# A change to a kernel

A Trainium2 kernel in Tile for eight cores. Each change is traced through the code before it is run; then its result is given, and at the end why.

## The inputs

From the reference program:

~~~python
kernel_name = 'mk_xattn_seq_d1_seqx_r4_edb9d5'
~~~

The reference program's inputs, by name, type and shape, before any split over the cores:

~~~text
x: bfloat16 [8, 256, 256]
ctx_1024: bfloat16 [8, 256, 256]
mask_BxSxS2_fk0: bfloat16 [8, 256, 256]
L0_xattn_Wq: bfloat16 [256, 256]
L0_xattn_bq: bfloat16 [256]
L0_xattn_Wk: bfloat16 [256, 256]
L0_xattn_bk: bfloat16 [256]
L0_xattn_Wv: bfloat16 [256, 256]
L0_xattn_bv: bfloat16 [256]
L0_xattn_Wo: bfloat16 [256, 256]
L0_xattn_bo: bfloat16 [256]
L0_xattn_Wg: bfloat16 [256, 256]
L0_xattn_bg: bfloat16 [256]
L0_xattn_W1: bfloat16 [1024, 256]
L0_xattn_b1: bfloat16 [1024]
L0_xattn_W2: bfloat16 [256, 1024]
L0_xattn_b2: bfloat16 [256]
L0_xattn_g1: bfloat16 [256]
L0_xattn_be1: bfloat16 [256]
L0_xattn_g2: bfloat16 [256]
L0_xattn_be2: bfloat16 [256]
~~~

## The kernel

This version passes the check below.

~~~python
from contextlib import ExitStack
import concourse.bass as bass
import concourse.tile as tile
from concourse import mybir
from concourse.masks import make_identity
from concourse.libnrt import CoreAddress, get_dma_mask_from_physical
from concourse.replica_groups import logical_to_physical_core_id
F32 = mybir.dt.float32
BF = mybir.dt.bfloat16
ACT = mybir.ActivationFunctionType
ALU = mybir.AluOpType
ENG = mybir.EngineType
PFX = "L0_xattn_"
GROUPS = [list(range(8))]
LOW, MIN_RC, MAX_RC = 1.0e-34, 1.0e-34, 1.0e33
SHIFT = -74.0
def mask_to_rank0(rank):
    return get_dma_mask_from_physical(logical_to_physical_core_id(rank, 0), logical_to_physical_core_id(0, 0))
def input_shard_spec():
    b = (("core_a", "core_b", "hbm"), None, None)
    return {"x": b, "ctx_1024": b, "mask_BxSxS2_fk0": b}
def kernel(tc, ins, outs):
    nc = tc.nc
    out = outs[0]
    W = {k: ins[PFX + k] for k in ("Wq", "bq", "Wk", "bk", "Wv", "bv", "Wo", "bo", "Wg", "bg", "W1", "b1", "W2", "b2", "g1", "be1", "g2", "be2")}
    with ExitStack() as st:
        cp = st.enter_context(tc.sbuf_pool(name="const", bufs=1))
        wk = st.enter_context(tc.sbuf_pool(name="work", bufs=2))
        pp = st.enter_context(tc.sbuf_pool(name="pexp", bufs=4))
        ps = st.enter_context(tc.psum_pool(name="ps", bufs=1))
        res = cp.tile([128, 2, 256], BF, name="res")
        with tc.manual_schedule(engines={ENG.Pool, ENG.PE, ENG.Activation, ENG.DVE}):
            last, good, redo = compute(nc, tc, ins, W, cp, wk, pp, ps, res)
        tc.hold_ready_signals(GROUPS, behind=last.ins)
        res2 = cp.tile([128, 2, 256], BF, name="res2")
        ok = nc.values_load(good[0:1, 0:1], min_val=0, max_val=1)
        with tc.If(ok < 1):
            redo(res2)
        fine = nc.values_load(good[0:1, 0:1], engines=(ENG.Pool, ENG.SP), min_val=0, max_val=1)
        with tc.If(fine < 1):
            nc.sync.dma_start(out=res[:], in_=res2[:])
        every = [cp.tile([128, 8, 256], BF, name=f"every{s}") for s in range(2)]
        n_inc = sum(bin(mask_to_rank0(r)).count("1") for r in range(1, 8))
        with tc.collective(replica_groups=GROUPS, shared_outs=[e[:] for e in every], sems=2) as cc:
            for s in range(2):
                for arm in tc.SwitchCoreId([ENG.Pool, ENG.SP], n=512):
                    rank = arm.logical % 8
                    if rank == 0:
                        if s == 0:
                            cc.wait_entry_barrier(synchronizes=[e[:] for e in every])
                        nc.sync.dma_start(out=out[0, s * 128:(s + 1) * 128, :], in_=res[:, s, :])
                        cc.wait_inc(cc.sems[s], n_inc, acquire=[every[s][:]])
                        nc.sync.dma_start(out=out[1:8, s * 128:(s + 1) * 128, :].rearrange("b p d -> p b d"), in_=every[s][:, 1:8, :])
                    else:
                        base = arm.logical - rank
                        tp = logical_to_physical_core_id(base, arm.node_id_4)
                        tgt = CoreAddress.from_physical(tp)
                        cc.remote_dma(every[s][:, rank, :], res[:, s, :], remote_sem=cc.sems[s], pid=tgt.pnc, routing_id=tgt.rid,
                                      dma_engine_mask=get_dma_mask_from_physical(arm.pa.phys, tp))
def compute(nc, tc, ins, W, cp, wk, pp, ps, res):
    V, A, P, T = nc.vector, nc.scalar, nc.gpsimd, nc.tensor
    mm = T.matmul
    x_sb = cp.tile([128, 2, 256], BF, name="x_sb")
    nc.sync.dma_start(out=x_sb[:, 0, :], in_=ins["x"][0, :128, :])
    A.dma_start(out=x_sb[:, 1, :], in_=ins["x"][0, 128:, :])
    m_sb = cp.tile([128, 2, 256], BF, name="m_sb")
    nc.sync.dma_start(out=m_sb[:], in_=ins["mask_BxSxS2_fk0"][0].rearrange("(s p) t -> p s t", p=128))
    A.preload_act_table_set("natural_log_exp_and_others")
    WT = {}
    for n, src, kk, oo in (("Wq", W["Wq"][:, :], 2, 256), ("Wk", W["Wk"][:, :], 2, 256), ("Wv", W["Wv"][:, :], 2, 256), ("Wo", W["Wo"][:, :], 2, 256),
                           ("ctx", ins["ctx_1024"][0], 2, 256), ("Wg", W["Wg"][:, :], 2, 256), ("W1", W["W1"][:, :], 2, 1024), ("W2", W["W2"][:, :], 8, 256)):
        WT[n] = cp.tile([128, kk, oo], BF, name=n + "T")
        nc.sync.dma_start_transpose(out=WT[n][:], in_=src)
    count = [0]
    def bank(i, shape, dt, name):
        count[0] += 1
        return ps.tile(shape, dt, name=f"{name}_{count[0]}", offset=2048 * i)
    z = cp.tile([128, 128], BF, name="z")
    V.memset(z[:], 0.0)
    def keep_busy(n, b=0, w=4):
        wps = bank(b, [128, w, 128], F32, "wps")
        for _ in range(n):
            mm(wps[:], lhsT=z[:], rhs=z[:, None, :].to_broadcast([128, w, 128]), start=True, stop=True)
    keep_busy(6)
    keep_busy(1, 0, 2)
    par = [cp.tile([6 - 2 * g, 128], BF, name=f"par{g}") for g in range(2)]
    bt = cp.tile([128, 1792], BF, name="bt")
    V.memset(bt[:], 0.0)
    BO = {"bv": 0, "bo": 256, "b2": 512, "b1": 768}
    rows = {"g1": (0, 0), "be1": (0, 2), "bq": (0, 4), "g2": (1, 0), "be2": (1, 2)}
    def load_par(n):
        g, r = rows[n]
        P.dma_start(out=par[g][r:r + 2, :], in_=W[n][:].rearrange("(k p) -> k p", p=128))
    def load_bias(n):
        P.dma_start(out=bt[0:1, BO[n]:BO[n] + W[n].shape[0]], in_=W[n][:].rearrange("(o d) -> o d", o=1))
    for n in ("g1", "be1", "bq"):
        load_par(n)
    ident = cp.tile([128, 128], BF, name="ident")
    iot = cp.tile([128, 8], mybir.dt.int32, name="iot")
    P.iota(iot[:], pattern=[[-16, 8]], base=0, channel_multiplier=1)
    make_identity(nc, ident[:])
    va = cp.tile([128, 2, 16, 17], BF, name="va")
    low = cp.tile([128, 16, 17], BF, name="low")
    big = cp.tile([128, 128], BF, name="big")
    pmx = [cp.tile([128, 4, 128], BF, name=f"pmx{i}") for i in range(2)]
    def pool_loads(names):
        for n in names:
            if n == "bg":
                P.dma_start(out=bt[1:2, 256:512], in_=W["bg"][:].rearrange("(o d) -> o d", o=1))
            elif n in rows:
                load_par(n)
            else:
                load_bias(n)
    def pool_constants():
        P.memset(va[:, :, :, 16:17], 1.0)
        P.memset(low[:], 0.0)
        P.memset(low[0:1, :, 16:17], LOW)
        P.tensor_copy(pmx[0][:], pm[:, 0:4, None].to_broadcast([128, 4, 128]))
        P.tensor_scalar(big[:], ident[:], 4.0e9, None, op0=ALU.mult)
    pool_loads(("bv",))
    pm = cp.tile([128, 8], F32, name="pm")
    ge = cp.tile([128, 8], F32, name="ge")
    V.tensor_scalar(ge[:], iot[:], 0, None, op0=ALU.is_ge)
    V.tensor_scalar(pm[:], iot[:], 15, None, op0=ALU.is_le)
    V.tensor_tensor(pm[:], pm[:], ge[:], op=ALU.mult)
    c_neg1e9 = cp.tile([128, 1], F32, name="c_neg1e9")
    V.memset(c_neg1e9[:], -1.0e9)
    c_eps = cp.tile([128, 1], F32, name="c_eps")
    V.memset(c_eps[:], 1e-5)
    c_mhalf = cp.tile([128, 1], F32, name="c_mhalf")
    V.memset(c_mhalf[:], -0.5)
    ones = cp.tile([128, 128], BF, name="ones")
    V.memset(ones[:], 1.0)
    A.activation(pmx[1][:], pm[:, 4:8, None].to_broadcast([128, 4, 128]), ACT.Identity)
    sel2 = cp.tile([128, 128], BF, name="sel2")
    def bias(ps, n):
        mm(ps, lhsT=sel2[:], rhs=bt[:, BO[n]:BO[n] + 256], start=True, stop=False)
    def biasT(ps, n, o, first):
        mm(ps, lhsT=bt[:, BO[n] + o:BO[n] + o + 128], rhs=sel2[:, :ps.shape[-1]], start=first, stop=False)
    mv = cp.tile([128, 2, 2], F32, name="mv1")
    st1 = cp.tile([128, 2, 6], F32, name="st1")
    rstd1 = cp.tile([128, 2, 1], F32, name="rstd1")
    def ln1_stats(s):
        V.bn_stats(st1[:, s, :], x_sb[:, s, :])
    def ln1_aggr(s):
        V.bn_aggr(mv[:, s, :], st1[:, s, :])
        A.activation(rstd1[:, s, :], mv[:, s, 1:2], ACT.Ln, bias=c_eps[:], scale=1.0)
        A.activation(rstd1[:, s, :], rstd1[:, s, :], ACT.Exp, scale=-0.5)
    mneg = cp.tile([128, 2, 256], BF, name="mneg")
    ln1_stats(0)
    V.tensor_scalar(sel2[:], iot[:, 0:1].to_broadcast([128, 128]), 1, None, op0=ALU.is_le)
    ln1_aggr(0)
    ln1_stats(1)
    ln1_aggr(1)
    V.tensor_scalar(mneg[:], m_sb[:], -1.0, None, op0=ALU.add)
    pool_loads(("bo", "bg", "g2", "be2", "b1", "b2"))
    pool_constants()
    wT = cp.tile([128, 2, 256], BF, name="wT")
    mT_ps = bank(4, [128, 2, 256], BF, "mT_ps")
    for q in range(2):
        for t in range(2):
            T.transpose(mT_ps[:, t, q * 128:(q + 1) * 128], m_sb[:, q, t * 128:(t + 1) * 128], ident[:])
    w0 = cp.tile([128, 2], BF, name="w0")
    prm = [cp.tile([128, 6 - 2 * g], F32, name=f"prm{g}") for g in range(2)]
    pps = [None, None]
    def tr_prm(g):
        n = par[g].shape[0]
        pps[g] = bank(5 - g, [128, n], BF, "pps")
        T.transpose(pps[g][:], par[g][:], ident[:n, :n])
    def make_prm(g):
        V.tensor_copy(prm[g][:], pps[g][:])
    def col(n, i):
        g, r = rows[n]
        return prm[g][:, r + i:r + i + 1]
    tr_prm(0)
    keep_busy(1, 0, 2)
    xh = cp.tile([128, 2, 256], BF, name="xh")
    psT = [[bank(6 - 4 * s + k, [128, 128], BF, "psT") for k in range(2)] for s in range(2)]
    xnT = cp.tile([128, 2, 256], BF, name="xnT")
    qT = cp.tile([128, 2, 256], BF, name="qT")
    kT = cp.tile([128, 2, 256], BF, name="kT")
    qm = cp.tile([128, 2, 16, 128], BF, name="qm")
    def ln1(s):
        V.tensor_scalar(xh[:, s, :], x_sb[:, s, :], mv[:, s, 0:1], rstd1[:, s, :], op0=ALU.subtract, op1=ALU.mult)
        for k in range(2):
            T.transpose(psT[s][k][:], xh[:, s, k * 128:(k + 1) * 128], ident[:])
    def ln1_evac(s):
        A.activation(xnT[:, 0, s * 128:(s + 1) * 128], psT[s][0][:], ACT.Identity, bias=col("be1", 0), scale=col("g1", 0))
        V.tensor_scalar(xnT[:, 1, s * 128:(s + 1) * 128], psT[s][1][:], col("g1", 1), col("be1", 1), op0=ALU.mult, op1=ALU.add)
    def proj(o, n, m, ss=slice(0, 256)):
        for k in range(2):
            mm(o, lhsT=WT[n][:, k, m * 128:(m + 1) * 128], rhs=xnT[:, k, ss], start=(k == 0), stop=(k == 1))
    ln1(0)
    A.activation(wT[:, :, 0:128], mT_ps[:, :, 0:128], ACT.Exp, bias=c_neg1e9[:], scale=1.0e9)
    make_prm(0)
    zs = bank(0, [128, 1], F32, "zs")
    xs = bank(1, [128, 2], F32, "xs")
    rz = cp.tile([128, 1], F32, name="rz")
    g1z = cp.tile([128, 2], F32, name="g1z")
    xm = cp.tile([128, 2], BF, name="xm")
    ln1(1)
    V.tensor_scalar(w0[:], wT[:, :, 0], 1.0e-6, None, op0=ALU.max)
    for t in range(2):
        mm(zs[:], lhsT=ones[:], rhs=w0[:, t:t + 1], start=(t == 0), stop=(t == 1))
    for k in range(2):
        for t in range(2):
            mm(xs[:, k:k + 1], lhsT=xh[:, t, k * 128:(k + 1) * 128], rhs=w0[:, t:t + 1], start=(t == 0), stop=(t == 1))
    ln1_evac(0)
    V.reciprocal(rz[:], zs[:])
    ln1_evac(1)
    A.activation(wT[:, :, 128:256], mT_ps[:, :, 128:256], ACT.Exp, bias=c_neg1e9[:], scale=1.0e9)
    V.tensor_scalar(g1z[:], prm[0][:, 0:2], rz[:], -1.0, op0=ALU.mult, op1=ALU.mult)
    V.tensor_tensor(g1z[:], xs[:], g1z[:], op=ALU.mult)
    V.tensor_tensor(xm[:], g1z[:], prm[0][:, 2:4], op=ALU.subtract)
    q00 = bank(0, [128, 128], F32, "q")
    q01 = bank(6, [128, 128], F32, "q")
    q1 = bank(7, [128, 256], F32, "q")
    k0 = bank(1, [128, 256], F32, "k")
    k1 = bank(4, [128, 256], F32, "k")
    km = bank(5, [128, 2], F32, "km")
    proj(q00[:], "Wq", 0, slice(0, 128))
    for h in range(0, 4, 2):
        V.scalar_tensor_tensor(qm[:, 0, h:h + 2, :], q00[:, None, :].to_broadcast([128, 2, 128]), col("bq", 0),
                               pm[:, h:h + 2, None].to_broadcast([128, 2, 128]), op0=ALU.add, op1=ALU.mult)
    proj(k0[:], "Wk", 0)
    for m2 in range(2):
        for k in range(2):
            mm(km[:, m2:m2 + 1], lhsT=WT["Wk"][:, k, m2 * 128:(m2 + 1) * 128], rhs=xm[:, k:k + 1], start=(k == 0), stop=(k == 1))
    proj(q01[:], "Wq", 0, slice(128, 256))
    proj(q1[:], "Wq", 1)
    proj(k1[:], "Wk", 1)
    vps = bank(5, [128, 2, 256], F32, "v_")
    def make_v(t):
        bias(vps[:, t, :], "bv")
        for k in range(2):
            mm(vps[:, t, :], lhsT=xnT[:, k, t * 128:(t + 1) * 128], rhs=WT["Wv"][:, k, :], start=False, stop=(k == 1))
    def make_qm(s, h, n, eng=V):
        return eng.tensor_tensor(qm[:, s, h:h + n, :], qT[:, h // 8, None, s * 128:(s + 1) * 128].to_broadcast([128, n, 128]), pmx[h % 8 // 4][:, :n, :], op=ALU.mult)
    nkm = cp.tile([128, 2], F32, name="nkm")
    A.activation(nkm[:], km[:], ACT.Identity)
    A.activation(kT[:, 0, :], k0[:], ACT.Identity, bias=nkm[:, 0:1], scale=1.0)
    A.activation(qT[:, 0, 0:128], q00[:], ACT.Identity, bias=col("bq", 0), scale=1.0)
    A.activation(qT[:, 0, 128:256], q01[:], ACT.Identity, bias=col("bq", 0), scale=1.0)
    V.tensor_scalar(qT[:, 1, :], q1[:], col("bq", 1), None, op0=ALU.add)
    scs, pvs, pw = {}, {}, {}
    ON_PE = (7,)
    def scores(c):
        s, c4 = c // 4, c % 4
        m = c4 // 2
        scs[c] = bank(2 * (c % 2), [128, 2, 512], F32, "sc")
        for t in range(2):
            o = scs[c][:, t, :].rearrange("p (h s) -> p h s", h=4)
            tt = slice(t * 128, (t + 1) * 128)
            if c == 0:
                continue
            mm(o, lhsT=kT[:, m, tt], rhs=qm[:, s, 4 * c4:4 * c4 + 4, :], start=True, stop=(c not in ON_PE))
            if c in ON_PE:
                mm(o, lhsT=mneg[:, s, tt], rhs=big[:, None, :].to_broadcast([128, 4, 128]), start=False, stop=True)
        if c == 0:
            for t in range(2):
                for h in range(0, 4, 2):
                    o = scs[c][:, t, :].rearrange("p (h s) -> p h s", h=4)
                    mm(o[:, h:h + 2, :], lhsT=kT[:, 0, t * 128:(t + 1) * 128], rhs=qm[:, 0, h:h + 2, :], start=True, stop=True)
    def expo(c):
        pw[c] = pp.tile([128, 2, 4, 128], BF, name="p")
        for ts in ((0, 2),) if c in range(1, 7) else ((0, 1), (1, 2)):
            A.activation(pw[c][:, ts[0]:ts[1]].rearrange("p t h s -> p t (h s)"), scs[c][:, ts[0]:ts[1], :], ACT.Exp, bias=SHIFT, scale=0.25)
    def mul(c):
        s = c // 4
        if c in ON_PE:
            return
        w = pp.tile([128, 2, 4, 128], BF, name="pw")
        V.tensor_tensor(w[:], pw[c][:], wT[:, :, None, s * 128:(s + 1) * 128].to_broadcast([128, 2, 4, 128]), op=ALU.mult)
        pw[c] = w
    def pv0(s):
        pvs[s] = bank(6 + s, [128, 16, 17], F32, "pv")
        mm(pvs[s][:], lhsT=sel2[:], rhs=low[:], start=True, stop=False)
    def pvm(c):
        s, c4 = c // 4, c % 4
        for j in range(4):
            h = 4 * c4 + j
            for t in range(2):
                mm(pvs[s][:, h, :], lhsT=pw[c][:, t, j, :], rhs=va[:, t, h, :], start=False, stop=(c4 == 3 and j == 3 and t == 1))
    X = [{}, {}]
    def pre(s, half):
        ss = slice(s * 128, (s + 1) * 128)
        if half == 0:
            X[s]["pr"] = bank(4 + s, [128, 256], F32, "pr")
            bias(X[s]["pr"][:], "bo")
            mm(X[s]["pr"][:], lhsT=ident[:], rhs=x_sb[:, s, :], start=False, stop=False)
        else:
            for k in range(2):
                mm(X[s]["pr"][:], lhsT=WT["ctx"][:, k, ss], rhs=WT["Wg"][:, k, :], start=False, stop=False)
    def norm(s):
        o = X[s]["o"] = wk.tile([128, 16, 16], BF, name="o")
        rc = wk.tile([128, 16, 1], F32, name="rc")
        V.reciprocal(rc[:], pvs[s][:, :, 16:17])
        X[s]["rc"] = rc
        V.tensor_tensor(o[:], pvs[s][:, :, 0:16], rc[:].to_broadcast([128, 16, 16]), op=ALU.mult)
    def oT(s):
        oT_ps = X[s]["oT_ps"] = bank(6, [128, 2, 128], BF, "oT_ps")
        of = X[s]["o"][:].rearrange("p h d -> p (h d)")
        for k in range(2):
            T.transpose(oT_ps[:, k, :], of[:, k * 128:(k + 1) * 128], ident[:])
    def oT_evac(s):
        t = X[s]["oT"] = wk.tile([128, 2, 128], BF, name="oT")
        V.tensor_copy(t[:], X[s]["oT_ps"][:])
    def wo(s):
        for k in range(2):
            mm(X[s]["pr"][:], lhsT=X[s]["oT"][:, k, :], rhs=WT["Wo"][:, k, :], start=False, stop=(k == 1))
    def stats(s):
        st6 = wk.tile([128, 6], F32, name="st6")
        V.bn_stats(st6[:], X[s]["pr"][:])
        X[s]["mv"] = wk.tile([128, 2], F32, name="mv2")
        V.bn_aggr(X[s]["mv"][:], st6[:])
    def rstd(s):
        r = X[s]["rstd"] = wk.tile([128, 1], F32, name="rstd")
        if s == 0:
            P.tensor_tensor(r[:], X[s]["mv"][:, 1:2], c_eps[:], op=ALU.add)
            P.tensor_tensor(r[:], r[:], c_mhalf[:], op=ALU.pow)
        else:
            A.activation(r[:], X[s]["mv"][:, 1:2], ACT.Ln, bias=c_eps[:], scale=1.0)
            A.activation(r[:], r[:], ACT.Exp, scale=-0.5)
    def t2(s):
        t = X[s]["t2"] = wk.tile([128, 256], F32, name="t2")
        A.activation(t[:], X[s]["pr"][:], ACT.Identity)
    def t2h(s):
        t = X[s]["t2h"] = wk.tile([128, 256], BF, name="t2h")
        for k in range(2):
            kc = slice(k * 128, (k + 1) * 128)
            V.tensor_scalar(t[:, kc], X[s]["pr"][:, kc], X[s]["mv"][:, 0:1], X[s]["rstd"][:], op0=ALU.subtract, op1=ALU.mult)
    def lT(s):
        X[s]["lT_ps"] = [bank(2 + k, [128, 128], BF, "lT")[:] for k in range(2)]
        for k in range(2):
            T.transpose(X[s]["lT_ps"][k], X[s]["t2h"][:, k * 128:(k + 1) * 128], ident[:])
    def lT_evac(s):
        l = X[s]["lT"] = [wk.tile([128, 128], BF, name=f"lTs{k}") for k in range(2)]
        A.activation(l[0][:], X[s]["lT_ps"][0], ACT.Identity, bias=col("be2", 0), scale=col("g2", 0))
        V.tensor_scalar(l[1][:], X[s]["lT_ps"][1], col("g2", 1), col("be2", 1), op0=ALU.mult, op1=ALU.add)
    def ffn1_bias(s, which=(0, 1)):
        n = X[s]["n"] = 2 if s == 0 else 4
        per = 8 // n
        h = X[s].setdefault("hp", {})
        hT = X[s].setdefault("hT", {})
        for i in which:
            b = (0, 1)[i] if s == 0 else (4, 6, 0, 1)[i]
            h[i] = bank(b, [128, per, 128], F32, "hp")[:]
            hT[i] = wk.tile([128, per, 128], BF, name=f"hT{s}_{i}")
            for j in range(per):
                biasT(h[i][:, j, :], "b1", (i * per + j) * 128, j == 0)
    def ffn1(s, i):
        n = X[s]["n"]
        for j in range(8 // n):
            f = i * 8 // n + j
            for k in range(2):
                mm(X[s]["hp"][i][:, j, :], lhsT=WT["W1"][:, k, f * 128:(f + 1) * 128], rhs=X[s]["lT"][k][:], start=False, stop=(j == 8 // n - 1 and k == 1))
    def relu(s, i, on_act):
        if on_act:
            A.activation(X[s]["hT"][i][:], X[s]["hp"][i], ACT.Relu)
        else:
            V.tensor_scalar(X[s]["hT"][i][:], X[s]["hp"][i], 0.0, None, op0=ALU.max)
    def ffn2_bias(s):
        X[s]["yo"] = bank(7 - 5 * s, [128, 256], F32, "yo")
        bias(X[s]["yo"][:], "b2")
    def ffn2(s, i, last):
        n = X[s]["n"]
        for j in range(8 // n):
            f = i * 8 // n + j
            mm(X[s]["yo"][:], lhsT=X[s]["hT"][i][:, j, :], rhs=WT["W2"][:, f, :], start=False, stop=(j == 8 // n - 1 and last))
    def final(s, res=res):
        V.tensor_tensor(res[:, s, :], X[s]["yo"][:], X[s]["t2"][:], op=ALU.add)
    off = cp.tile([128, 2, 16], BF, name="off")
    good = cp.tile([1, 1], mybir.dt.int32, name="good")
    def check(s):
        r = X[s]["rc"][:].rearrange("p h o -> p (h o)")
        c = wk.tile([128, 16], F32, name="clamped")
        P.tensor_scalar(c[:], r, MIN_RC, MAX_RC, op0=ALU.max, op1=ALU.min)
        P.tensor_tensor(off[:, s, :], c[:], r, op=ALU.subtract)
    def verdict():
        n = bank(7, [1, 32], F32, "n")
        mm(n[:], lhsT=ones[:, 0:1], rhs=off[:].rearrange("p s h -> p (s h)"), start=True, stop=True)
        tot = wk.tile([1, 1], F32, name="tot")
        V.tensor_reduce(tot[:], n[:], axis=mybir.AxisListType.X, op=ALU.add)
        V.tensor_scalar(good[:], tot[:], 0.0, None, op0=ALU.is_equal)
    def redo(res2):
        bk = wk.tile([2, 128], BF, name="bk")
        nc.sync.dma_start(out=bk[:], in_=W["bk"][:].rearrange("(k p) -> k p", p=128))
        bps = bank(0, [128, 2], BF, "bps")
        T.transpose(bps[:], bk[:], ident[:2, :2])
        bkc = wk.tile([128, 2], F32, name="bkc")
        V.tensor_copy(bkc[:], bps[:])
        kf = wk.tile([128, 2, 256], BF, name="kf")
        for m in range(2):
            k_ = bank(1 + m, [128, 256], F32, "kf")
            for k in range(2):
                mm(k_[:], lhsT=WT["Wk"][:, k, m * 128:(m + 1) * 128], rhs=xnT[:, k, :], start=(k == 0), stop=(k == 1))
            V.tensor_scalar(kf[:, m, :], k_[:], bkc[:, m:m + 1], None, op0=ALU.add)
        for s in range(2):
            pvs[s] = bank(7, [128, 16, 17], F32, "pv")
            for c in range(4):
                sc = bank(2 * (c % 2), [128, 4, 256], F32, "scx")
                for j in range(4):
                    h = 4 * c + j
                    mm(sc[:, j, :], lhsT=qm[:, s, h, :], rhs=kf[:, h // 8, :], start=(j % 2 == 0), stop=False)
                for j in range(4):
                    mm(sc[:, j, :], lhsT=big[:], rhs=mneg[:, s, :], start=False, stop=(j % 2 == 1))
                nmax = wk.tile([128, 4], F32, name="nmax")
                V.tensor_reduce(nmax[:], sc[:], axis=mybir.AxisListType.X, op=ALU.max)
                V.tensor_scalar(nmax[:], nmax[:], -0.25, None, op0=ALU.mult)
                p = wk.tile([128, 4, 256], BF, name="pf")
                pT_ps = bank(4 + c % 2, [128, 2, 4, 128], BF, "pT")
                for j in range(4):
                    A.activation(p[:, j, :], sc[:, j, :], ACT.Exp, bias=nmax[:, j:j + 1], scale=0.25)
                    for t in range(2):
                        T.transpose(pT_ps[:, t, j, :], p[:, j, t * 128:(t + 1) * 128], ident[:])
                pw[0] = wk.tile([128, 2, 4, 128], BF, name="pTs")
                V.tensor_copy(pw[0][:], pT_ps[:])
                for j in range(4):
                    h = 4 * c + j
                    for t in range(2):
                        mm(pvs[s][:, h, :], lhsT=pw[0][:, t, j, :], rhs=va[:, t, h, :], start=(h == 0 and t == 0), stop=(h == 15 and t == 1))
            rest(s, res2)
    def rest(s, res2):
        X[s] = {}
        norm(s)
        pre(s, 0)
        pre(s, 1)
        oT(s)
        oT_evac(s)
        wo(s)
        stats(s)
        rstd(s)
        t2(s)
        t2h(s)
        lT(s)
        lT_evac(s)
        n = 2 if s == 0 else 4
        ffn1_bias(s, range(n))
        for i in range(n):
            ffn1(s, i)
            relu(s, i, True)
        ffn2_bias(s)
        for i in range(n):
            ffn2(s, i, i == n - 1)
        final(s, res2)
    scores(0)
    expo(0)
    make_qm(0, 4, 4)
    for h in range(0, 16, 4):
        last = make_qm(1, h, 4, P)
    V.tensor_scalar(kT[:, 1, :], k1[:], nkm[:, 1:2], None, op0=ALU.add)
    scores(1)
    expo(1)
    make_v(0)
    tr_prm(1)
    make_v(1)
    make_qm(0, 8, 4)
    make_qm(0, 12, 4)
    make_prm(1)
    V.tensor_copy(va[:, :, :, 0:16], vps[:].rearrange("p t (h d) -> p t h d", d=16))
    scores(2)
    expo(2)
    mul(0)
    pre(0, 0)
    pv0(0)
    scores(3)
    expo(3)
    pre(0, 1)
    pvm(0)
    mul(1)
    scores(4)
    expo(4)
    pre(1, 0)
    pvm(1)
    mul(2)
    scores(5)
    expo(5)
    pvm(2)
    mul(3)
    pvm(3)
    norm(0)
    check(0)
    scores(6)
    expo(6)
    pv0(1)
    mul(4)
    scores(7)
    expo(7)
    oT(0)
    pvm(4)
    mul(5)
    oT_evac(0)
    mul(6)
    wo(0)
    pvm(5)
    stats(0)
    rstd(0)
    pvm(6)
    pvm(7)
    t2h(0)
    norm(1)
    check(1)
    t2(0)
    pre(1, 1)
    ffn1_bias(0)
    keep_busy(1, 3)
    lT(0)
    oT(1)
    oT_evac(1)
    lT_evac(0)
    wo(1)
    stats(1)
    rstd(1)
    verdict()
    ffn1(0, 0)
    ffn1(0, 1)
    ffn1_bias(1, (0, 1))
    relu(0, 0, True)
    relu(0, 1, True)
    t2h(1)
    ffn2_bias(0)
    ffn2(0, 0, False)
    ffn2(0, 1, True)
    lT(1)
    lT_evac(1)
    t2(1)
    ffn1_bias(1, (2, 3))
    final(0)
    for i in range(4):
        ffn1(1, i)
        relu(1, i, i % 2 == 1)
        if i == 0:
            ffn2_bias(1)
    for i in range(4):
        ffn2(1, i, i == 3)
    final(1)
    return last, good, redo
~~~

## The check

Each version is built for the chip and then run in the instruction-level simulator with its race detector on. The run must end, and the outputs must be finite and agree with the reference within bounds. A version can fail by a data race, a semaphore race, a deadlock, NaN or inf, wrong values, a read of memory that it has not written, or a refusal by the build. The simulator fills memory that was never written with NaN and refuses most reads of bytes that still belong to an earlier tile. Tile gives a tile its slot at its first write; tiles of one tag take their slots in the order in which the code first writes them, while other ready work may be reordered; a deadlock over slots is found when the kernel is built.

## Change 1, to the kernel above

~~~diff
--- before.py
+++ after.py
@@ -77,12 +77,13 @@
         return ps.tile(shape, dt, name=f"{name}_{count[0]}", offset=2048 * i)
     z = cp.tile([128, 128], BF, name="z")
     V.memset(z[:], 0.0)
-    def keep_busy(n, b=0, w=4):
-        wps = bank(b, [128, w, 128], F32, "wps")
-        for _ in range(n):
-            mm(wps[:], lhsT=z[:], rhs=z[:, None, :].to_broadcast([128, w, 128]), start=True, stop=True)
-    keep_busy(6)
-    keep_busy(1, 0, 2)
+    def keep_busy(*widths, b=0):
+        wps = bank(b, [128, 4, 128], F32, "wps")
+        for w in widths:
+            mm(wps[:, :w, :], lhsT=z[:], rhs=z[:, None, :].to_broadcast([128, w, 128]), start=True, stop=True)
+    keep_busy(4, 4, 4, 4, 4, 4, 2)
+    iot = cp.tile([128, 8], mybir.dt.int32, name="iot")
+    P.iota(iot[:], pattern=[[-16, 8]], base=0, channel_multiplier=1)
     par = [cp.tile([6 - 2 * g, 128], BF, name=f"par{g}") for g in range(2)]
     bt = cp.tile([128, 1792], BF, name="bt")
     V.memset(bt[:], 0.0)
@@ -96,8 +97,6 @@
     for n in ("g1", "be1", "bq"):
         load_par(n)
     ident = cp.tile([128, 128], BF, name="ident")
-    iot = cp.tile([128, 8], mybir.dt.int32, name="iot")
-    P.iota(iot[:], pattern=[[-16, 8]], base=0, channel_multiplier=1)
     make_identity(nc, ident[:])
     va = cp.tile([128, 2, 16, 17], BF, name="va")
     low = cp.tile([128, 16, 17], BF, name="low")
@@ -172,8 +171,8 @@
     def col(n, i):
         g, r = rows[n]
         return prm[g][:, r + i:r + i + 1]
+    keep_busy(2)
     tr_prm(0)
-    keep_busy(1, 0, 2)
     xh = cp.tile([128, 2, 256], BF, name="xh")
     psT = [[bank(6 - 4 * s + k, [128, 128], BF, "psT") for k in range(2)] for s in range(2)]
     xnT = cp.tile([128, 2, 256], BF, name="xnT")
@@ -192,13 +191,13 @@
             mm(o, lhsT=WT[n][:, k, m * 128:(m + 1) * 128], rhs=xnT[:, k, ss], start=(k == 0), stop=(k == 1))
     ln1(0)
     A.activation(wT[:, :, 0:128], mT_ps[:, :, 0:128], ACT.Exp, bias=c_neg1e9[:], scale=1.0e9)
-    make_prm(0)
     zs = bank(0, [128, 1], F32, "zs")
     xs = bank(1, [128, 2], F32, "xs")
     rz = cp.tile([128, 1], F32, name="rz")
-    g1z = cp.tile([128, 2], F32, name="g1z")
+    xg = cp.tile([128, 2], F32, name="xg")
     xm = cp.tile([128, 2], BF, name="xm")
     ln1(1)
+    make_prm(0)
     V.tensor_scalar(w0[:], wT[:, :, 0], 1.0e-6, None, op0=ALU.max)
     for t in range(2):
         mm(zs[:], lhsT=ones[:], rhs=w0[:, t:t + 1], start=(t == 0), stop=(t == 1))
@@ -209,9 +208,8 @@
     V.reciprocal(rz[:], zs[:])
     ln1_evac(1)
     A.activation(wT[:, :, 128:256], mT_ps[:, :, 128:256], ACT.Exp, bias=c_neg1e9[:], scale=1.0e9)
-    V.tensor_scalar(g1z[:], prm[0][:, 0:2], rz[:], -1.0, op0=ALU.mult, op1=ALU.mult)
-    V.tensor_tensor(g1z[:], xs[:], g1z[:], op=ALU.mult)
-    V.tensor_tensor(xm[:], g1z[:], prm[0][:, 2:4], op=ALU.subtract)
+    V.scalar_tensor_tensor(xg[:], xs[:], rz[:], prm[0][:, 0:2], op0=ALU.mult, op1=ALU.mult)
+    V.tensor_tensor(xm[:], xg[:], prm[0][:, 2:4], op=ALU.add)
     q00 = bank(0, [128, 128], F32, "q")
     q01 = bank(6, [128, 128], F32, "q")
     q1 = bank(7, [128, 256], F32, "q")
@@ -237,7 +235,7 @@
     def make_qm(s, h, n, eng=V):
         return eng.tensor_tensor(qm[:, s, h:h + n, :], qT[:, h // 8, None, s * 128:(s + 1) * 128].to_broadcast([128, n, 128]), pmx[h % 8 // 4][:, :n, :], op=ALU.mult)
     nkm = cp.tile([128, 2], F32, name="nkm")
-    A.activation(nkm[:], km[:], ACT.Identity)
+    A.activation(nkm[:], km[:], ACT.Identity, scale=-1.0)
     A.activation(kT[:, 0, :], k0[:], ACT.Identity, bias=nkm[:, 0:1], scale=1.0)
     A.activation(qT[:, 0, 0:128], q00[:], ACT.Identity, bias=col("bq", 0), scale=1.0)
     A.activation(qT[:, 0, 128:256], q01[:], ACT.Identity, bias=col("bq", 0), scale=1.0)
@@ -247,9 +245,14 @@
     def scores(c):
         s, c4 = c // 4, c % 4
         m = c4 // 2
-        scs[c] = bank(2 * (c % 2), [128, 2, 512], F32, "sc")
+        b = 2 * (c % 2)
+        if c in (0, 7):
+            scs[c] = [bank(b + t, [128, 512], F32, "sc")[:] for t in range(2)]
+        else:
+            sc = bank(b, [128, 2, 512], F32, "sc")
+            scs[c] = [sc[:, t, :] for t in range(2)] + [sc]
         for t in range(2):
-            o = scs[c][:, t, :].rearrange("p (h s) -> p h s", h=4)
+            o = scs[c][t].rearrange("p (h s) -> p h s", h=4)
             tt = slice(t * 128, (t + 1) * 128)
             if c == 0:
                 continue
@@ -259,12 +262,15 @@
         if c == 0:
             for t in range(2):
                 for h in range(0, 4, 2):
-                    o = scs[c][:, t, :].rearrange("p (h s) -> p h s", h=4)
+                    o = scs[c][t].rearrange("p (h s) -> p h s", h=4)
                     mm(o[:, h:h + 2, :], lhsT=kT[:, 0, t * 128:(t + 1) * 128], rhs=qm[:, 0, h:h + 2, :], start=True, stop=True)
     def expo(c):
         pw[c] = pp.tile([128, 2, 4, 128], BF, name="p")
-        for ts in ((0, 2),) if c in range(1, 7) else ((0, 1), (1, 2)):
-            A.activation(pw[c][:, ts[0]:ts[1]].rearrange("p t h s -> p t (h s)"), scs[c][:, ts[0]:ts[1], :], ACT.Exp, bias=SHIFT, scale=0.25)
+        if c in (0, 7):
+            for t in range(2):
+                A.activation(pw[c][:, t].rearrange("p h s -> p (h s)"), scs[c][t], ACT.Exp, bias=SHIFT, scale=0.25)
+        else:
+            A.activation(pw[c][:].rearrange("p t h s -> p t (h s)"), scs[c][2][:], ACT.Exp, bias=SHIFT, scale=0.25)
     def mul(c):
         s = c // 4
         if c in ON_PE:
@@ -497,9 +503,9 @@
     rstd(0)
     pvm(6)
     pvm(7)
-    t2h(0)
     norm(1)
     check(1)
+    t2h(0)
     t2(0)
     pre(1, 1)
     ffn1_bias(0)
~~~

### Trace

1. The diff, in order.
 - `keep_busy(*widths, b=0)` replaces `keep_busy(n, b=0, w=4)`. Its tile is always `[128, 4, 128]` F32 in bank `b`, and `b` can now be set only by keyword. The first two calls merge into `keep_busy(4, 4, 4, 4, 4, 4, 2)`.
 - `iot` and its iota move ahead of the Pool DMAs.
 - `keep_busy(2)` comes before `tr_prm(0)` instead of `keep_busy(1, 0, 2)` after it.
 - `make_prm(0)` moves behind `ln1(1)`.
 - `g1z` becomes `xg`; three Vector operations become two, the sign of `xm` flips, and `nkm` takes `scale=-1.0`.
 - `scs[c]` becomes a list: one tile per bank for chunks 0 and 7, one two-bank tile otherwise. `expo` follows it.
 - `t2h(0)` moves behind `norm(1)` and `check(1)`.

2. Early `keep_busy` calls. The old pair issued six matmuls of width 4 in one tile and one of width 2 in a second tile. The new call issues widths 4,4,4,4,4,4,2 in one tile: 128·4·4 = 2048 bytes, exactly bank 0. `wps[:, :w, :]` and the broadcast of `z` have equal shapes. `keep_busy(2)` means one matmul of width 2 in bank 0. Bank 0's next tile is `zs`, first written after `ln1(1)`, and no reader of `wps` exists. These calls are sound.

3. Are all callers converted? The body of the schedule still holds `keep_busy(1, 3)`, directly after `ffn1_bias(0)`. The last hunk ends with `ffn1_bias(0)` as context and leaves the call as it was. Under the old signature it meant n=1, b=3: one width-4 matmul in bank 3. Under the new one it means widths=(1, 3), b=0: two matmuls, widths 1 and 3, in bank 0.

4. Who owns bank 0 at that point? `ffn1_bias(0)` runs with s=0, so n=2, per=4, and `b = (0, 1)[i]`. For i=0 it makes `h[0] = bank(0, [128, 4, 128], F32, "hp")`, all 2048 bytes of bank 0, and writes it with four `biasT` matmuls, the first with `start=True`. So bank 0 belongs to `hp` of half 0, in an open accumulation group.

5. When does that `hp` end? Its remaining accesses are `ffn1(0, 0)`, eight matmuls with `start=False`, and `relu(0, 0, True)`, a ScalarE read. Both come in the code after `keep_busy(1, 3)`, `lT(0)`, `oT(1)`, `wo(1)` and `verdict()`. The release of the tile depends on all its accessors, so it follows `relu(0, 0, True)`.

6. What does the new `wps` need? It is another tile with `offset=2048 * 0`, so its bytes are exactly those of `hp`. It takes its place at its first write, the width-1 matmul, which therefore has to await the release of `hp`. That release needs `relu(0, 0, True)`, which needs `ffn1(0, 0)` on TensorE.

7. Can TensorE run `ffn1(0, 0)` ahead of the `wps` matmul? The whole of `compute` is under `tc.manual_schedule(engines={ENG.Pool, ENG.PE, ENG.Activation, ENG.DVE})`, so the PE order is the order of the code, and the Trainium skill states that matmuls start and complete in program order. The cycle is: `wps` matmul awaits release of `hp`; release awaits `relu(0, 0)`; that awaits `ffn1(0, 0)`; that stands behind the `wps` matmul. Nothing in the printed code breaks it, and a slot cycle of this kind is found while the kernel is built.

8. Would the kernel be right if the two tiles were merely allowed to overlap? No. Under the Trainium skill's PSUM rules a `start=True` matmul clears the written-bits of the whole 2 KiB bank and overwrites its own columns. `ffn1(0, 0)` would then lose the `b1` bias, or its read would touch bytes now owned by another tile. The line is faulty in either reading.

9. `iot` move. The iota writes `iot` on Pool before the par loads; the readers `ge`, `pm` and `sel2` come later on Vector under the same name. This closes on the iota line itself.

10. `make_prm(0)` later. It reads `pps[0]` in bank 5, whose next tile is `km`, much later. The first readers of `prm[0]` are in `ln1_evac(0)`, which still follows. On PE, `ln1(1)` writes banks 2 and 3, not 5, so no dependency turns back.

11. Sign algebra. Old: xm = −(xs·rz·g1) − be1 and nkm = km. New: xg = (xs·rz)·g1, xm = xg + be1, nkm = −km. `kT` thus gets the same bias up to rounding. `scalar_tensor_tensor` has one PSUM tensor, `xs`, one SBUF tensor, `prm[0]`, and an SBUF scalar: at most one tensor input from PSUM, so it is legal.

12. `scs`. Chunk 0: tiles of 2048 bytes in banks 0 and 1, written per t and read as `scs[c][t]`, 512 columns each. Middle chunk 3: banks 2 and 3, `scs[c][2][:]` is `[128, 2, 512]`, matching `p t (h s)`. Chunk 7: banks 2 and 3 separately, after chunk 5's two-bank tile was read by `expo(5)`, earlier on ScalarE. Half t=0 can start its exponential without t=1. Shapes and order agree.

13. `t2h(0)` later. Vector does `norm(1)`, which needs `pvm(7)` on PE; that stands before every PE consumer of `t2h(0)`. `lT(0)` follows both. No cycle arises here.

14. Weighing. One fault remains, and it holds on every schedule: the unconverted `keep_busy(1, 3)` claims bank 0 in the middle of `hp`'s life. The slot wait is met first, at build time, ahead of any read or value. Forecast: the build will report a deadlock; less likely, overlap would be let through and show as a foreign-tile read or wrong values.

Verdict before the run: it deadlocks (chance of passing: 3 in 100).

### Result

The version deadlocked.

~~~text
concourse.bass_interp.DeadlockException: Deadlock detected!
Tile wps_36_485 (needed by I-486, InstMatmult from kernel.py::83) is waiting for a slot of tag 'offset=0 bytes=2048 bufs=1 align_bytes=32' of pool 'ps' (bufs=1); all of that tag's slots are held by hp_34_473.
If the tiles on a line above must be live at the same time, raise bufs= for their tag or give some of them another tag.
If tiles on the same bytes must be live at the same time, give one of them other bytes, for example with offset= or a larger ring window.
Core 0, ins I-487, InstMatmult from kernel.py::83 deadlocked waiting for instruction I-486, InstMatmult from kernel.py::83 to start in instruction I-487
Core 0, ins I-490, InstMatmult from kernel.py::341 deadlocked waiting for instruction I-487, InstMatmult from kernel.py::83 to start in instruction I-490
Core 0, ins I-491, InstMatmult from kernel.py::341 deadlocked waiting for instruction I-490, InstMatmult from kernel.py::341 to start in instruction I-491
Core 0, ins I-493, InstMatmult from kernel.py::310 deadlocked waiting for instruction I-491, InstMatmult from kernel.py::341 to start in instruction I-493
Core 0, ins I-494, InstMatmult from kernel.py::310 deadlocked waiting for instruction I-493, InstMatmult from kernel.py::310 to start in instruction I-494
Core 0, ins I-496, InstTensorCopy from kernel.py::313 deadlocked waiting for instruction I-494, InstMatmult from kernel.py::310 to complete in instruction I-496
Core 0, ins I-496, InstTensorCopy from kernel.py::313 deadlocked waiting for instruction I-493, InstMatmult from kernel.py::310 to complete in instruction I-496
Core 0, ins I-499, InstActivation from kernel.py::344 deadlocked waiting for instruction I-490, InstMatmult from kernel.py::341 to complete in instruction I-499
Core 0, ins I-500, InstTensorScalarPtr from kernel.py::345 deadlocked waiting for instruction I-491, InstMatmult from kernel.py::341 to complete in instruction I-500
[cut]
~~~

## Trying a fix

Steps 3 to 7 already found this fault. wps_36_485 is the tile of the unconverted keep_busy(1, 3), now widths 1 and 3 in bank 0; I-486 is its first matmul, and hp_34_473 is the half-0 tile of ffn1_bias(0) that holds the slot. The cut message shows matmuls queued behind it.

~~~diff
--- before.py
+++ after.py
@@ -510,5 +510,5 @@
     pre(1, 1)
     ffn1_bias(0)
-    keep_busy(1, 3)
+    keep_busy(4, b=3)
     lT(0)
     oT(1)
~~~

The call again means one width-4 matmul in bank 3, as in the passing kernel. Bank 3 was last held by the second tile of chunk 7, whose reader expo(7) stands earlier in the code, and the next tile there is lT, written afterwards. The other calls already use widths. The remaining risk is a second fault hidden by the build-time deadlock, in the split scs tiles, the moved t2h(0) or the rounding of xm; the trace checked these, so it weighs little. Chance of passing: 90 in 100.

The patched version passed the check.

The run confirms that `keep_busy(4, b=3)` removes the deadlock and that no further fault stops the check; it does not prove each hunk of the change alone, and the patched version was not run on a chip. The patch cures the fault for the check: it restores the one width-4 matmul in bank 3. It gives up no part of the change, and the two earlier calls already pass widths, so no other place needs mending.

## Why change 1 failed

The deciding rule is that a slot held by a live tile cannot be given to a second tile on the same bytes. The message states it; the engine order comes from the code. Before the change, the second argument of `keep_busy(1, 3)` named bank 3. Its previous reader, `expo(7)`, needs only TensorE work that stands ahead of the call, so the slot could be released.

On a chip. The build stops while the instructions are being ordered, so no program exists and nothing reaches a chip.

The trace in hindsight. The forecast was right. Steps 3 to 7 decided it: the unconverted call, its new meaning, the owner of bank 0 and the order on TensorE.

Recounted: `ffn1(0, 0)` has 4·2 = 8 matmuls, each `hp` tile of `ffn1_bias(0)` has 2048 bytes, and `psT[1]` lies in banks 6 − 4 + k, that is 2 and 3. Step 8, on allowed overlap, was not run. The patched version keeps the edits of steps 9 to 13 and passed as a whole; no run tested any of them alone. No second fault showed.

To carry over. When a helper's positional parameters change meaning, check every remaining call against the new signature; for a call that claims a PSUM bank, check which tile is live there and whether any of its remaining accesses is, or depends on, work queued behind the call on the call's engine.
